# Rework of the graph-attention kernel's accumulator layout, LayerNorm tail, projection bias rows and setup ordering

A Trainium2 kernel in raw Bass, reviewed for correctness before it was run.

## The reference

~~~python
import numpy as np
import jax
import jax.numpy as jnp
def _softmax(x, axis=-1):
    return jax.nn.softmax(x, axis=axis)
def _gelu(x):
    return jax.nn.gelu(x, approximate=True)
def _silu(x):
    return jax.nn.silu(x)
def _sigmoid(x):
    return jax.nn.sigmoid(x)
def _layernorm(x, axis=-1, eps=1e-05):
    m = jnp.mean(x, axis=axis, keepdims=True)
    v = jnp.var(x, axis=axis, keepdims=True)
    return (x - m) / jnp.sqrt(v + eps)
def _scatter_add(tgt, idx, src, axis=0):
    return tgt.at[idx].add(src)
def _segment_sum(src, seg, n):
    return jax.ops.segment_sum(src, seg, n)
kernel_name = 'mk_gnn_resnorm_d1_gnn_r8_220b8f'
def setup_inputs(seed: int=0):
    np.random.seed(seed)
    _w = jnp.asarray
    def _rec_inputs():
        import jax
        import jax.numpy as jnp
        _gk = jax.random.key(seed)
        x = -0.0005121 + 1.001 * jax.random.normal(jax.random.fold_in(_gk, 1), (6250, 64), jnp.float32)
        _s = jax.random.randint(jax.random.fold_in(_gk, 2), (100000,), 0, 6250, jnp.int32)
        _d = jax.random.randint(jax.random.fold_in(_gk, 3), (100000,), 0, 6250, jnp.int32)
        _loop = jnp.arange(6250, dtype=jnp.int32)
        src = jnp.concatenate([_s, _d, _loop])
        dst = jnp.concatenate([_d, _s, _loop])
        _o = jnp.argsort(dst, stable=True)
        src = src[_o]
        dst = dst[_o]
        edge_attr_64 = -8.16379e-05 + 0.999858 * jax.random.normal(jax.random.fold_in(_gk, 11), (206250, 64), jnp.float32)
        return (x, src, dst, edge_attr_64)
    x, src, dst, edge_attr_64 = _rec_inputs()
    def _L0_gnn_setup():
        import jax, jax.numpy as jnp
        import numpy as np
        N = 6250
        EG = 200000
        IN = 64
        OUT = 64
        H = 4
        D = OUT // H
        key = jax.random.key(seed)
        ks = jax.random.split(key, 12)
        s = 1.0 / np.sqrt(IN)
        return {'x': jax.random.normal(ks[0], (N, IN), jnp.float32), 'edge_attr': jax.random.normal(ks[1], (EG, IN), jnp.float32), 'edge_index': jax.random.randint(ks[2], (2, EG), 0, N, jnp.int32), 'Wq': jax.random.uniform(ks[3], (OUT, IN), jnp.float32, -s, s), 'bq': jax.random.uniform(ks[4], (OUT,), jnp.float32, -s, s), 'Wk': jax.random.uniform(ks[5], (OUT, IN), jnp.float32, -s, s), 'bk': jax.random.uniform(ks[6], (OUT,), jnp.float32, -s, s), 'We': jax.random.uniform(ks[7], (OUT, IN), jnp.float32, -s, s), 'be': jax.random.uniform(ks[8], (OUT,), jnp.float32, -s, s), 'Wv': jax.random.uniform(ks[9], (OUT, IN), jnp.float32, -s, s), 'bv': jax.random.uniform(ks[10], (OUT,), jnp.float32, -s, s)}
    _L0_gnn_all = _L0_gnn_setup()
    _L0_gnn_in = {k: v for k, v in _L0_gnn_all.items() if k in ('Wq', 'bq', 'Wk', 'bk', 'We', 'be', 'Wv', 'bv')}
    del _L0_gnn_all
    return {'x': x, 'src': src, 'dst': dst, 'edge_attr_64': edge_attr_64, 'L0_gnn_Wq': _L0_gnn_in['Wq'], 'L0_gnn_bq': _L0_gnn_in['bq'], 'L0_gnn_Wk': _L0_gnn_in['Wk'], 'L0_gnn_bk': _L0_gnn_in['bk'], 'L0_gnn_We': _L0_gnn_in['We'], 'L0_gnn_be': _L0_gnn_in['be'], 'L0_gnn_Wv': _L0_gnn_in['Wv'], 'L0_gnn_bv': _L0_gnn_in['bv']}
def reference(x, src, dst, edge_attr_64, L0_gnn_Wq, L0_gnn_bq, L0_gnn_Wk, L0_gnn_bk, L0_gnn_We, L0_gnn_be, L0_gnn_Wv, L0_gnn_bv):
    import jax
    import jax.numpy as jnp
    def _L0_gnn_ref(x, edge_attr, edge_index, Wq, bq, Wk, bk, We, be, Wv, bv):
        import jax, jax.numpy as jnp
        import numpy as np
        N = 6250
        EG = 200000
        IN = 64
        OUT = 64
        H = 4
        D = OUT // H
        n = x.shape[0]
        Qh = (x @ Wq.T + bq).reshape(n, H, D)
        Kh = (x @ Wk.T + bk).reshape(n, H, D)
        Vh = (x @ Wv.T + bv).reshape(n, H, D)
        Ee = (edge_attr @ We.T + be).reshape(-1, H, D)
        src = edge_index[0]
        dst = edge_index[1]
        score = (Kh[src] * Qh[dst] * (1.0 / np.sqrt(D)) * Ee).sum(-1)
        score = jnp.exp(jnp.clip(score, -5.0, 5.0))
        msg = Vh[src] * score[..., None]
        wV = jax.ops.segment_sum(msg, dst, num_segments=n)
        return wV.reshape(n, H * D)
    edge_index = jnp.stack([src, dst])
    x = _layernorm(x + _L0_gnn_ref(x, edge_attr_64, edge_index, L0_gnn_Wq, L0_gnn_bq, L0_gnn_Wk, L0_gnn_bk, L0_gnn_We, L0_gnn_be, L0_gnn_Wv, L0_gnn_bv), axis=-1)
    return x
_drawn_inputs = setup_inputs
def setup_inputs(seed=0):
    import zlib
    import numpy as np
    out = dict(_drawn_inputs(seed))
    spreads = {}
    factors = {'L0_gnn_bq': 2.919}
    for name, (base, spread) in spreads.items():
        noise = np.random.default_rng([zlib.crc32(name.encode()), seed]).standard_normal(out[name].shape)
        drawn = base * np.exp(spread * noise) if base else spread * noise
        out[name] = jnp.asarray(drawn.astype(out[name].dtype))
    for name, factor in factors.items():
        out[name] = (out[name] * factor).astype(out[name].dtype)
    return out
~~~

## The kernel before

This version passed the check below.

~~~python
from contextlib import ExitStack
import concourse.bass as bass
from concourse import mybir
F32 = mybir.dt.float32
BF16 = mybir.dt.bfloat16
I32 = mybir.dt.int32
ALU = mybir.AluOpType
ACT = mybir.ActivationFunctionType
AX_X = mybir.AxisListType.X
ds = bass.ds
P = 128
N = 6250
E = 206250
F = 64
H = 4
D = F // H
CLIP = 5.0
EPS = 1e-5
W = 64
T = 8
PAIRS = T // 2
TILES = -(-E // P)
G = -(-TILES // T)
LAST_PAIRS = (TILES - (G - 1) * T + 1) // 2
SLOTS = 4
EARLY = 3
ITERS = (G - 1) // SLOTS
NT = -(-N // P)
NPAD = NT * P
PASSES = -(-NPAD // W)
BASE_MAX = NPAD - W
CH = 7
CHUNKS = NT // CH
GPAD = (ITERS + 2) * SLOTS
assert CHUNKS * CH == NT and PASSES * W == NPAD and N < NPAD
assert ITERS * SLOTS < G <= GPAD and TILES % 2 == 0
def gnn_kernel(nc, xT, x_by_node, w_kvq, We_t, be_row, src_tab, dst_tab, dst_first, attr, out):
    ctx = ExitStack()
    with ctx:
        def sb(name, shape, dt):
            return ctx.enter_context(nc.sbuf_tensor(name, shape, dt))
        def ps(name, shape, dt):
            return ctx.enter_context(nc.psum_tensor(name, shape, dt))
        def sem(name):
            return ctx.enter_context(nc.semaphore(name))
        kv_table = nc.dram_tensor("kv_table", [NPAD, 2 * F], F32, kind="Internal").ap()
        q_table = nc.dram_tensor("q_table", [NPAD, 3 * F], BF16, kind="Internal").ap()
        xT_sb = sb("xT_sb", [F + 1, NPAD], F32)
        w_sb = sb("w_sb", [F + 1, 3 * F], F32)
        kv_stage = sb("kv_stage", [P, NT, 2 * F], F32)
        q_stage = sb("q_stage", [P, NT, 3, F], BF16)
        q_rest = sb("q_rest", [P, 2, CH, F], F32)
        acc = sb("acc", [P, NPAD], F32)
        src_sb = sb("src_sb", [P, GPAD * T], I32)
        dst_i = sb("dst_i", [P, G, T], I32)
        dst_rel = sb("dst_rel", [P, G, T], F32)
        first_i = sb("first_i", [P, G], I32)
        base_f = sb("base_f", [P, G], F32)
        base_i = sb("base_i", [P, G], I32)
        limits = sb("limits", [P, 2], F32)
        limits_all = sb("limits_all", [P, 2], F32)
        flags = sb("flags", [P, 4], F32)
        passes_i = sb("passes_i", [P, 1], I32)
        iota_i = sb("iota_i", [P, W], I32)
        ident = sb("ident", [P, P], F32)
        fold = sb("fold", [P, F], F32)
        fold_c = sb("fold_c", [P, F], F32)
        ones = sb("ones", [P, P], F32)
        be_sb = sb("be_sb", [P, T, F], F32)
        we_sb = sb("we_sb", [P, 2 * F], F32)
        idx = sb("idx", [P, SLOTS, T], I32)
        kv = sb("kv", [P, SLOTS, T, 2 * F], F32)
        attr_sb = sb("attr_sb", [P, SLOTS, PAIRS * P], F32)
        q_win = sb("q_win", [P, SLOTS, 2, 3, F], BF16)
        onehot = sb("onehot", [P, 2, T, W], F32)
        onehot_t = sb("onehot_t", [P, PAIRS, P], BF16)
        kq = sb("kq", [P, T, F], F32)
        kqe = sb("kqe", [P, T, F], F32)
        score = sb("score", [P, T * H], F32)
        score_c = sb("score_c", [P, T * H], F32)
        msg = sb("msg", [P, 2, T, F], F32)
        sq_sb = sb("sq_sb", [P, 2, CH, F], F32)
        y_sb = sb("y_sb", [P, NT, F], F32)
        var = sb("var", [P, NT], F32)
        var_e = sb("var_e", [P, NT], F32)
        std = sb("std", [P, NT], F32)
        rstd = sb("rstd", [P, NT], F32)
        ee_ps = [ps(f"ee_ps{i}", [P, T, F], F32) for i in range(2)]
        qe_ps = [ps(f"qe_ps{i}", [P, T, F], F32) for i in range(2)]
        oht_ps = ps("oht_ps", [P, PAIRS, P], F32)
        sum_ps = ps("sum_ps", [P, 4, P], F32)
        iota_bank = ps("iota_bank", [P, 512], F32)
        exp_bank = ps("exp_bank", [P, T, F], F32)
        iota_ps = iota_bank[:, 0:W]
        p_ps = exp_bank[:].rearrange("p a b -> p (a b)")[:, 0:T * H]
        kv_banks = [ee_ps[0], ee_ps[1], qe_ps[0], qe_ps[1]]
        q_banks = [oht_ps, sum_ps]
        def bank(b, n):
            return b[:].rearrange("p a b -> p (a b)")[:, 0:n]
        w_loaded = sem("w_loaded")
        x_loaded = [sem(f"x_loaded{i}") for i in range(CHUNKS)]
        dst_loaded = sem("dst_loaded")
        src_loaded = sem("src_loaded")
        we_loaded = sem("we_loaded")
        acc_loaded = sem("acc_loaded")
        acc_zeroed = sem("acc_zeroed")
        idx_set = sem("idx_set")
        consts_zeroed = sem("consts_zeroed")
        ident_zeroed = sem("ident_zeroed")
        ident_set = sem("ident_set")
        iota_set = sem("iota_set")
        wq_scaled = sem("wq_scaled")
        kv_computed = sem("kv_computed")
        kv_staged = sem("kv_staged")
        q_computed = sem("q_computed")
        q_part0 = sem("q_part0")
        q_rested = sem("q_rested")
        q_part1 = sem("q_part1")
        q_staged = sem("q_staged")
        kv_stored = sem("kv_stored")
        q_stored = sem("q_stored")
        dst_step = sem("dst_step")
        limits_set = sem("limits_set")
        limits_joined = sem("limits_joined")
        h_centered = sem("h_centered")
        squared = sem("squared")
        var_summed = sem("var_summed")
        eps_added = sem("eps_added")
        std_rooted = sem("std_rooted")
        rstd_made = sem("rstd_made")
        y_done = sem("y_done")
        y_stored = sem("y_stored")
        attr_loaded = [sem(f"attr_loaded{j}") for j in range(SLOTS)]
        q_loaded = [sem(f"q_loaded{j}") for j in range(SLOTS)]
        kv_gathered = [sem(f"kv_gathered{j}") for j in range(SLOTS)]
        slot_ready = sem("slot_ready")
        gathers_begun = sem("gathers_begun")
        onehot_made = sem("onehot_made")
        ee_made = sem("ee_made")
        onehot_turned = sem("onehot_turned")
        onehot_t_made = sem("onehot_t_made")
        qe_made = sem("qe_made")
        kq_made = sem("kq_made")
        kqe_made = sem("kqe_made")
        score_summed = sem("score_summed")
        score_clipped = sem("score_clipped")
        exp_made = sem("exp_made")
        msg_made = sem("msg_made")
        sums_made = sem("sums_made")
        acc_added = sem("acc_added")
        window_moved = sem("window_moved")
        pass_sems = range(attr_loaded[0].num, window_moved.num + 1)
        assert len(pass_sems) == 3 * SLOTS + 16
        def pairs_of(g):
            return LAST_PAIRS if isinstance(g, int) and g == G - 1 else PAIRS
        def gather(pool, g, slot):
            for t in range(2 * pairs_of(g)):
                pool.indirect_dma_start(
                    out=kv[:, slot, t, :], out_offset=None, in_=kv_table,
                    in_offset=bass.IndirectOffsetOnAxis(ap=idx[:, slot, t:t + 1], axis=0))\
                    .then_inc(kv_gathered[slot], 16)
        def copy_indices(dve, g, slot):
            return dve.tensor_copy(idx[:, slot, :], src_sb[:, ds(g * T, T)])
        with nc.Block() as block:
            @block.sync
            def _(sp):
                sp.dma_start(w_sb[:, :], w_kvq).then_inc(w_loaded, 16)
                for c in range(CHUNKS):
                    cols = slice(c * CH * P, (c + 1) * CH * P)
                    sp.dma_start(xT_sb[:, cols], xT[:, cols]).then_inc(x_loaded[c], 16)
                kv_rows = kv_table.rearrange("(p t) f -> p t f", t=NT)
                q_rows = q_table.rearrange("(p t) (s f) -> p t s f", t=NT, s=3)
                for c in range(CHUNKS):
                    sp.wait_ge(kv_staged, 2 * (c + 1))
                    sp.dma_start(kv_rows[:, c * CH:(c + 1) * CH, :],
                                 kv_stage[:, c * CH:(c + 1) * CH, :]).then_inc(kv_stored, 16)
                sp.wait_ge(acc_zeroed, 1)
                sp.dma_start(acc[0:F, :], x_by_node).then_inc(acc_loaded, 16)
                for c in range(CHUNKS):
                    sp.wait_ge(q_staged, c + 1)
                    sp.dma_start(q_rows[:, c * CH:(c + 1) * CH, :, :],
                                 q_stage[:, c * CH:(c + 1) * CH, :, :]).then_inc(q_stored, 16)
                sp.wait_ge(we_loaded, 16 * 3)
                sp.wait_ge(acc_loaded, 16)
                sp.wait_ge(q_stored, 16 * CHUNKS)
            @block.gpsimd
            def _(pool):
                pool.memset(we_sb[:, :], 0.0).then_inc(consts_zeroed, 1)
                pool.memset(be_sb[:, :, :], 0.0).then_inc(consts_zeroed, 1)
                pool.memset(q_win[:, :, :, :, :], 0.0).then_inc(consts_zeroed, 1)
                pool.memset(ones[:, :], 1.0).then_inc(consts_zeroed, 1)
                pool.memset(ident[:, :], 0.0).then_inc(ident_zeroed, 1)
                pool.wait_ge(ident_zeroed, 1)
                pool.affine_select(out=ident[:, :], in_=ident[:, :], compare_op=ALU.not_equal, fill=1.0,
                                   base=0, pattern=[[-1, P]], channel_multiplier=1).then_inc(ident_set, 1)
                pool.iota(iota_i[:, :], pattern=[[1, W]], base=0, channel_multiplier=0).then_inc(iota_set, 1)
                pool.memset(acc[:, :], 0.0).then_inc(acc_zeroed, 1)
                pool.wait_ge(limits_set, 2)
                pool.partition_all_reduce(limits_all[:, :], limits[:, :], P,
                                          bass.bass_isa.ReduceOp.max).then_inc(limits_joined, 1)
                pool.wait_ge(idx_set, SLOTS)
                pool.wait_ge(kv_stored, 16 * CHUNKS)
                for g in range(EARLY):
                    gather(pool, g, g)
            @block.tensor
            def _(pe):
                pe.wait_ge(w_loaded, 16)
                for c in range(CHUNKS):
                    pe.wait_ge(x_loaded[c], 16)
                    if c >= 2:
                        pe.wait_ge(kv_staged, 2 * (c - 1))
                    for k in range(CH):
                        t = c * CH + k
                        b = kv_banks[2 * (c % 2) + k // 4]
                        mm = pe.matmul(bank(b, 512)[:, (k % 4) * 2 * F:(k % 4 + 1) * 2 * F],
                                       xT_sb[:, t * P:(t + 1) * P], w_sb[:, 0:2 * F], start=True, stop=True)
                        if k == 3 or k == CH - 1:
                            mm.then_inc(kv_computed, 1)
                pe.wait_ge(wq_scaled, 1)
                for c in range(CHUNKS):
                    if c >= 2:
                        pe.wait_ge(q_rested, c - 1)
                    for k in range(CH):
                        t = c * CH + k
                        mm = pe.matmul(bank(q_banks[c % 2], 512)[:, k * F:(k + 1) * F],
                                       xT_sb[:, t * P:(t + 1) * P], w_sb[:, 2 * F:3 * F], start=True, stop=True)
                    mm.then_inc(q_computed, 1)
            @block.scalar
            def _(act):
                act.dma_start(dst_i[:, :, :], dst_tab).then_inc(dst_loaded, 16)
                act.dma_start(first_i[:, :], dst_first).then_inc(dst_loaded, 16)
                act.dma_start(src_sb[:, :], src_tab).then_inc(src_loaded, 16)
                act.wait_ge(consts_zeroed, 4)
                act.dma_start(we_sb[0:F, 0:F], We_t).then_inc(we_loaded, 16)
                act.dma_start(we_sb[F:2 * F, F:2 * F], We_t).then_inc(we_loaded, 16)
                act.dma_start(be_sb[0:1, :, :], be_row.unsqueeze(1).to_broadcast([1, T, F])).then_inc(we_loaded, 16)
                for c in range(CHUNKS):
                    for half, n in ((0, 4), (1, CH - 4)):
                        act.wait_ge(kv_computed, 2 * c + half + 1)
                        a = c * CH + 4 * half
                        act.copy(kv_stage[:, a:a + n, :],
                                 bank(kv_banks[2 * (c % 2) + half], n * 2 * F)
                                 .rearrange("p (t f) -> p t f", f=2 * F)).then_inc(kv_staged, 1)
                for c in range(CHUNKS):
                    cols = slice(c * CH, (c + 1) * CH)
                    act.wait_ge(q_computed, c + 1)
                    act.copy(q_stage[:, cols, 0, :], bank(q_banks[c % 2], CH * F)
                             .rearrange("p (t f) -> p t f", f=F)).then_inc(q_part0, 1)
                    act.wait_ge(q_rested, c + 1)
                    act.copy(q_stage[:, cols, 1, :], q_rest[:, c % 2, :, :]).then_inc(q_part1, 1)
            @block.vector
            def _(dve):
                dve.wait_ge(w_loaded, 16)
                dve.tensor_scalar(w_sb[:, 2 * F:3 * F], w_sb[:, 2 * F:3 * F], float(D) ** -0.5, None,
                                  ALU.mult).then_inc(wq_scaled, 1)
                dve.wait_ge(iota_set, 1)
                dve.tensor_copy(iota_ps, iota_i[:, :]).then_inc(dst_step, 1)
                dve.wait_ge(ident_set, 1)
                dve.tensor_tensor(fold[:, :], ident[:, 0:F], ident[:, F:2 * F], ALU.add).then_inc(dst_step, 1)
                dve.wait_ge(dst_step, 2)
                dve.tensor_scalar(fold_c[:, :], fold[:, :], -1.0 / F, None, ALU.add).then_inc(dst_step, 1)
                dve.wait_ge(src_loaded, 16)
                for j in range(SLOTS):
                    copy_indices(dve, j, j).then_inc(idx_set, 1)
                dve.wait_ge(dst_loaded, 32)
                dve.tensor_scalar(base_f[:, :], first_i[:, :], float(BASE_MAX), None, ALU.min).then_inc(dst_step, 1)
                dve.wait_ge(dst_step, 4)
                base_b = base_f[:, :].unsqueeze(2).to_broadcast([P, G, T])
                dve.tensor_tensor(dst_rel[:, :, :], dst_i[:, :, :], base_b, ALU.subtract).then_inc(dst_step, 1)
                dve.wait_ge(dst_step, 5)
                rel = dst_rel[:, :, :].rearrange("p g t -> p (g t)")
                dve.tensor_reduce(limits[:, 0:1], rel, AX_X, ALU.max).then_inc(limits_set, 1)
                dve.tensor_reduce(limits[:, 1:2], rel, AX_X, ALU.min, negate=True).then_inc(limits_set, 1)
                dve.wait_ge(limits_joined, 1)
                dve.tensor_scalar(flags[:, 0:1], limits_all[:, 0:1], float(W - 1), None, ALU.is_gt)\
                   .then_inc(dst_step, 1)
                dve.tensor_scalar(flags[:, 1:2], limits_all[:, 1:2], 0.0, None, ALU.is_gt).then_inc(dst_step, 1)
                dve.wait_ge(dst_step, 7)
                dve.tensor_tensor(flags[:, 2:3], flags[:, 0:1], flags[:, 1:2], ALU.max).then_inc(dst_step, 1)
                dve.wait_ge(dst_step, 8)
                dve.tensor_scalar(flags[:, 3:4], flags[:, 2:3], -1.0, 1.0, ALU.mult, ALU.add).then_inc(dst_step, 1)
                dve.tensor_scalar(passes_i[:, :], flags[:, 2:3], float(PASSES - 1), 1.0, ALU.mult, ALU.add)\
                   .then_inc(dst_step, 1)
                dve.wait_ge(dst_step, 10)
                dve.tensor_scalar(base_i[:, :], base_f[:, :], flags[:, 3:4], None, ALU.mult).then_inc(dst_step, 1)
                dve.scalar_tensor_tensor(out=dst_rel[:, :, :], in0=base_b, scalar=flags[:, 2:3],
                                         in1=dst_rel[:, :, :], op0=ALU.mult, op1=ALU.add).then_inc(dst_step, 1)
                dve.wait_ge(dst_step, 12)
                for c in range(CHUNKS):
                    cols = slice(c * CH, (c + 1) * CH)
                    dve.wait_ge(q_part0, c + 1)
                    dve.tensor_tensor(q_rest[:, c % 2, :, :],
                                      bank(q_banks[c % 2], CH * F).rearrange("p (t f) -> p t f", f=F),
                                      q_stage[:, cols, 0, :], ALU.subtract).then_inc(q_rested, 1)
                    dve.wait_ge(q_part1, c + 1)
                    dve.tensor_tensor(q_stage[:, cols, 2, :], q_rest[:, c % 2, :, :],
                                      q_stage[:, cols, 1, :], ALU.subtract).then_inc(q_staged, 1)
        passes = nc.values_load(passes_i[0:1, 0:1], min_val=1, max_val=PASSES)
        with nc.Fori(0, passes) as this_pass:
            with nc.Block() as block:
                @block.sync
                def _(sp):
                    def load(g, slot):
                        n = pairs_of(g) * P
                        sp.dma_start(attr_sb[:, slot, 0:n], attr[ds(g, 1), :, 0:n].rearrange("o p n -> (o p) n"))\
                          .then_inc(attr_loaded[slot], 16)
                        base = sp.value_load(base_i[0:1, ds(g, 1)], min_val=0, max_val=BASE_MAX)
                        rows = q_table[ds(base, W), :].rearrange("n (s f) -> n s f", s=3)
                        sp.dma_start(q_win[0:W, slot, 0, :, :], rows).then_inc(q_loaded[slot], 16)
                        sp.dma_start(q_win[W:2 * W, slot, 1, :, :], rows).then_inc(q_loaded[slot], 16)
                    def load_next(g, slot):
                        sp.wait_ge(ee_made, g - SLOTS + 1)
                        sp.wait_ge(qe_made, g - SLOTS + 1)
                        load(g, slot)
                    for j in range(SLOTS):
                        load(j, j)
                    with sp.Fori(0, ITERS - 1) as i:
                        for j in range(SLOTS):
                            load_next(i * SLOTS + (SLOTS + j), j)
                    for g in range(ITERS * SLOTS, G):
                        load_next(g, g % SLOTS)
                @block.gpsimd
                def _(pool):
                    def gather_next(g, slot):
                        pool.wait_ge(slot_ready, g - SLOTS + 1)
                        pool.sem_inc(gathers_begun, 1)
                        gather(pool, g, slot)
                    with pool.If(this_pass > 0):
                        for g in range(EARLY):
                            gather(pool, g, g)
                    for g in range(EARLY, SLOTS):
                        gather(pool, g, g)
                    with pool.Fori(0, ITERS - 1) as i:
                        for j in range(SLOTS):
                            gather_next(i * SLOTS + (SLOTS + j), j)
                    for g in range(ITERS * SLOTS, G):
                        gather_next(g, g % SLOTS)
                @block.tensor
                def _(pe):
                    def edges_and_onehot(g, slot, turn):
                        n = pairs_of(g)
                        pe.wait_ge(attr_loaded[slot], 16 * (turn + 1))
                        ee = bank(ee_ps[slot % 2], n * P)
                        pe.matmul(ee, ones[:, :], be_sb[:, 0:2 * n, :].rearrange("p t f -> p (t f)"),
                                  start=True, stop=False)
                        for k in range(n):
                            mm = pe.matmul(ee[:, k * P:(k + 1) * P], attr_sb[:, slot, k * P:(k + 1) * P],
                                           we_sb[:, :], start=False, stop=(k == n - 1))
                        mm.then_inc(ee_made, 1)
                        pe.wait_ge(onehot_made, g + 1)
                        for k in range(n):
                            mm = pe.transpose(oht_ps[:, k, :],
                                              onehot[:, slot % 2, 2 * k:2 * k + 2, :].rearrange("p t w -> p (t w)"),
                                              ident[:, :])
                        mm.then_inc(onehot_turned, 1)
                    def fetch_q(g, slot, turn):
                        n = pairs_of(g)
                        pe.wait_ge(q_loaded[slot], 32 * (turn + 1))
                        pe.wait_ge(onehot_t_made, g + 1)
                        for k in range(n):
                            for s in range(3):
                                mm = pe.matmul(bank(qe_ps[slot % 2], n * P)[:, k * P:(k + 1) * P],
                                               onehot_t[:, k, :], q_win[:, slot, :, s, :],
                                               start=(s == 0), stop=(s == 2))
                        mm.then_inc(qe_made, 1)
                    def sum_messages(g, slot):
                        n = pairs_of(g)
                        pe.wait_ge(msg_made, g + 1)
                        for k in range(n):
                            mm = pe.matmul(sum_ps[:, slot % 2, :],
                                           msg[:, slot % 2, 2 * k:2 * k + 2, :].rearrange("p t f -> p (t f)"),
                                           onehot[:, slot % 2, 2 * k:2 * k + 2, :].rearrange("p t w -> p (t w)"),
                                           start=(k == 0), stop=(k == n - 1))
                        mm.then_inc(sums_made, 1)
                    def step(g, slot, ahead, ahead_slot, ahead_turn):
                        if ahead is not None:
                            edges_and_onehot(ahead, ahead_slot, ahead_turn)
                        sum_messages(g, slot)
                        if ahead is not None:
                            fetch_q(ahead, ahead_slot, ahead_turn)
                    edges_and_onehot(0, 0, 0)
                    fetch_q(0, 0, 0)
                    with pe.Fori(0, ITERS) as i:
                        for j in range(SLOTS):
                            step(i * SLOTS + j, j, i * SLOTS + (j + 1), (j + 1) % SLOTS, i + (j + 1) // SLOTS)
                    for g in range(ITERS * SLOTS, G):
                        a = g + 1 if g + 1 < G else None
                        step(g, g % SLOTS, a, (g + 1) % SLOTS, (g + 1) // SLOTS)
                @block.scalar
                def _(act):
                    def keep_onehot(g):
                        n = pairs_of(g)
                        act.wait_ge(onehot_turned, g + 1)
                        act.copy(onehot_t[:, 0:n, :], oht_ps[:, 0:n, :]).then_inc(onehot_t_made, 1)
                    def step(g, ahead):
                        n = 2 * pairs_of(g) * H
                        act.wait_ge(score_clipped, g + 1)
                        act.activation(p_ps[:, 0:n], score_c[:, 0:n], ACT.Exp).then_inc(exp_made, 1)
                        if ahead is not None:
                            keep_onehot(ahead)
                    keep_onehot(0)
                    with act.Fori(0, ITERS) as i:
                        for j in range(SLOTS):
                            step(i * SLOTS + j, i * SLOTS + (j + 1))
                    for g in range(ITERS * SLOTS, G):
                        step(g, g + 1 if g + 1 < G else None)
                @block.vector
                def _(dve):
                    def make_onehot(g, slot):
                        n = 2 * pairs_of(g)
                        dve.tensor_tensor(onehot[:, slot % 2, 0:n, :],
                                          iota_ps.unsqueeze(1).to_broadcast([P, n, W]),
                                          dst_rel[:, ds(g, 1), 0:n].rearrange("p o t -> p (o t)")
                                          .unsqueeze(2).to_broadcast([P, n, W]),
                                          ALU.is_equal).then_inc(onehot_made, 1)
                    def step(g, slot, turn, ahead, next_indices):
                        n = 2 * pairs_of(g)
                        dve.wait_ge(kv_gathered[slot], 16 * T * (turn + 1) if n == T else 16 * (T * turn + n))
                        dve.wait_ge(qe_made, g + 1)
                        dve.tensor_tensor(kq[:, 0:n, :], kv[:, slot, 0:n, 0:F], qe_ps[slot % 2][:, 0:n, :],
                                          ALU.mult).then_inc(kq_made, 1)
                        dve.wait_ge(kq_made, g + 1)
                        dve.wait_ge(ee_made, g + 1)
                        dve.tensor_tensor(kqe[:, 0:n, :], kq[:, 0:n, :], ee_ps[slot % 2][:, 0:n, :],
                                          ALU.mult).then_inc(kqe_made, 1)
                        dve.wait_ge(kqe_made, g + 1)
                        dve.tensor_reduce(score[:, 0:n * H],
                                          kqe[:, 0:n, :].rearrange("p t (h d) -> p (t h) d", d=D),
                                          AX_X, ALU.add).then_inc(score_summed, 1)
                        dve.wait_ge(score_summed, g + 1)
                        dve.tensor_scalar(score_c[:, 0:n * H], score[:, 0:n * H], -CLIP, CLIP,
                                          ALU.max, ALU.min).then_inc(score_clipped, 1)
                        if ahead is not None:
                            make_onehot(ahead, (slot + 1) % SLOTS)
                        dve.wait_ge(exp_made, g + 1)
                        dve.tensor_tensor(msg[:, slot % 2, 0:n, :].rearrange("p t (h d) -> p t h d", d=D),
                                          kv[:, slot, 0:n, F:2 * F].rearrange("p t (h d) -> p t h d", d=D),
                                          p_ps[:, 0:n * H].rearrange("p (t h) -> p t h", h=H)
                                          .unsqueeze(3).to_broadcast([P, n, H, D]),
                                          ALU.mult).then_inc(msg_made, 1)
                        if next_indices is not None:
                            dve.wait_ge(msg_made, g + 1)
                            copy_indices(dve, next_indices, slot).then_inc(slot_ready, 1)
                        base = dve.value_load(base_i[0:1, ds(g, 1)], min_val=0, max_val=BASE_MAX)
                        nodes = ds(base, W)
                        dve.wait_ge(sums_made, g + 1)
                        dve.tensor_tensor(acc[0:F, nodes], acc[0:F, nodes], sum_ps[0:F, slot % 2, 0:W], ALU.add)
                        dve.tensor_tensor(acc[F:2 * F, nodes], acc[F:2 * F, nodes],
                                          sum_ps[F:2 * F, slot % 2, W:2 * W], ALU.add).then_inc(acc_added, 1)
                        dve.wait_ge(acc_added, g + 1)
                    make_onehot(0, 0)
                    with dve.Fori(0, ITERS) as i:
                        for j in range(SLOTS):
                            step(i * SLOTS + j, j, i, i * SLOTS + (j + 1), i * SLOTS + (SLOTS + j))
                    for g in range(ITERS * SLOTS, G):
                        step(g, g % SLOTS, g // SLOTS, g + 1 if g + 1 < G else None, None)
                    dve.tensor_scalar(iota_ps, iota_ps, float(W), None, ALU.add).then_inc(window_moved, 1)
                    dve.tensor_scalar(base_i[:, :], base_i[:, :], float(W), None, ALU.add).then_inc(window_moved, 1)
                    for j in range(SLOTS):
                        copy_indices(dve, j, j).then_inc(window_moved, 1)
                    dve.wait_ge(window_moved, 2 + SLOTS)
            nc.all_engine_barrier(sems_to_clear=pass_sems)
        with nc.Block() as block:
            h_banks = [bank(b, CH * F).rearrange("p (t f) -> p t f", f=F) for b in (
                ee_ps[0], ee_ps[1], qe_ps[0], qe_ps[1], oht_ps, sum_ps, exp_bank)]
            assert len(h_banks) == CHUNKS
            @block.tensor
            def _(pe):
                for c in range(CHUNKS):
                    for k in range(CH):
                        mm = pe.matmul(h_banks[c][:, k, :], acc[:, c * CH + k:NPAD:NT], fold_c[:, :],
                                       start=True, stop=True)
                    mm.then_inc(h_centered, 1)
            @block.scalar
            def _(act):
                def square(c):
                    act.wait_ge(h_centered, c + 1)
                    if c >= 2:
                        act.wait_ge(var_summed, c - 1)
                    act.activation(sq_sb[:, c % 2, :, :], h_banks[c], ACT.Square).then_inc(squared, 1)
                square(0)
                for c in range(CHUNKS):
                    if c + 1 < CHUNKS:
                        square(c + 1)
                    act.wait_ge(eps_added, c + 1)
                    act.activation(std[:, c * CH:(c + 1) * CH], var_e[:, c * CH:(c + 1) * CH], ACT.Sqrt)\
                       .then_inc(std_rooted, 1)
            @block.vector
            def _(dve):
                def variance(c):
                    cols = slice(c * CH, (c + 1) * CH)
                    dve.wait_ge(squared, c + 1)
                    dve.tensor_reduce(var[:, cols], sq_sb[:, c % 2, :, :], AX_X, ALU.add).then_inc(var_summed, 1)
                    dve.wait_ge(var_summed, c + 1)
                    dve.tensor_scalar(var_e[:, cols], var[:, cols], 1.0 / F, EPS, ALU.mult, ALU.add)\
                       .then_inc(eps_added, 1)
                variance(0)
                for c in range(CHUNKS):
                    cols = slice(c * CH, (c + 1) * CH)
                    if c + 1 < CHUNKS:
                        variance(c + 1)
                    dve.wait_ge(std_rooted, c + 1)
                    dve.reciprocal(rstd[:, cols], std[:, cols]).then_inc(rstd_made, 1)
                    dve.wait_ge(rstd_made, c + 1)
                    dve.tensor_tensor(y_sb[:, cols, :], h_banks[c],
                                      rstd[:, cols].unsqueeze(2).to_broadcast([P, CH, F]),
                                      ALU.mult).then_inc(y_done, 1)
            @block.sync
            def _(sp):
                for c in range(CHUNKS):
                    cols = slice(c * CH, (c + 1) * CH)
                    sp.wait_ge(y_done, c + 1)
                    sp.dma_start(out[:, cols, :], y_sb[:, cols, :]).then_inc(y_stored, 16)
                sp.wait_ge(y_stored, 16 * CHUNKS)
def kernel(x, src, dst, edge_attr_64, L0_gnn_Wq, L0_gnn_bq, L0_gnn_Wk, L0_gnn_bk, L0_gnn_We, L0_gnn_be,
           L0_gnn_Wv, L0_gnn_bv):
    import numpy as np
    import concourse.bacc as bacc
    from concourse.bass_utils import run_bass_kernel_spmd
    x, src, dst, edge_attr = (np.asarray(a) for a in (x, src, dst, edge_attr_64))
    Wq, bq, Wk, bk, We, be, Wv, bv = (np.asarray(a) for a in (
        L0_gnn_Wq, L0_gnn_bq, L0_gnn_Wk, L0_gnn_bk, L0_gnn_We, L0_gnn_be, L0_gnn_Wv, L0_gnn_bv))
    x_padded = np.zeros((NPAD, F), x.dtype)
    x_padded[:N] = x
    x_by_node = np.ascontiguousarray(x_padded.T)
    xT = np.ascontiguousarray(x_padded.reshape(P, NT, F).transpose(2, 1, 0)).reshape(F, NPAD)
    xT = np.concatenate([xT, np.ones((1, NPAD), x.dtype)], 0)
    w_kvq = np.concatenate([np.concatenate([Wk.T, Wv.T, Wq.T], 1), np.concatenate([bk, bv, bq])[None]], 0)
    def by_tile(a, fill, groups):
        padded = np.full(groups * T * P, fill, a.dtype)
        padded[:E] = a
        return np.ascontiguousarray(padded.reshape(groups * T, P).T)
    src_tab = by_tile(src, 0, GPAD)
    dst_tab = by_tile(dst, N, G).reshape(P, G, T)
    dst_first = np.ascontiguousarray(np.broadcast_to(dst[::T * P][None, :], (P, G)))
    attr = np.zeros((G * T * P, F), edge_attr.dtype)
    attr[:E] = edge_attr
    attr = np.ascontiguousarray(attr.reshape(G, PAIRS, 2, P, F).transpose(0, 2, 4, 1, 3)).reshape(G, 2 * F, PAIRS * P)
    arrays = {
        "xT": xT, "x_by_node": x_by_node, "w_kvq": np.ascontiguousarray(w_kvq), "We_t": np.ascontiguousarray(We.T),
        "be_row": np.ascontiguousarray(be[None, :]), "src_tab": src_tab, "dst_tab": dst_tab,
        "dst_first": dst_first, "attr": attr,
    }
    nc = bacc.Bacc("TRN2", target_bir_lowering=False, num_devices=1)
    args = [nc.dram_tensor(name, a.shape, mybir.dt.from_np(a.dtype), kind="ExternalInput").ap()
            for name, a in arrays.items()]
    out = nc.dram_tensor("out", (P, NT, F), F32, kind="ExternalOutput").ap()
    gnn_kernel(nc, *args, out)
    r = run_bass_kernel_spmd(nc, [arrays], core_ids=[0])
    return r.results[0]["out"].reshape(NPAD, F)[:N]
~~~

## The change

The revision keeps one 64-partition accumulator, sums each edge tile's messages with its own 64×64 matmul, and drops the two-half layout with its fold matrix. The tail transposes the accumulator into PSUM. VectorE then centres the rows explicitly, ScalarE squares and takes roots, and GpSimd does the final scaling. The projections use a full 128-row contraction, with ones written on chip and zero-padded weights. Setup is reordered so that the index load, the first gathers and the q split do not wait for the limits reduction.

~~~diff
--- before.py
+++ after.py
@@ -22,9 +22,9 @@
 TILES = -(-E // P)
 G = -(-TILES // T)
 LAST_PAIRS = (TILES - (G - 1) * T + 1) // 2
 SLOTS = 4
-EARLY = 3
+EARLY = 2
 ITERS = (G - 1) // SLOTS
 NT = -(-N // P)
 NPAD = NT * P
 PASSES = -(-NPAD // W)
@@ -44,14 +44,14 @@
         def sem(name):
             return ctx.enter_context(nc.semaphore(name))
         kv_table = nc.dram_tensor("kv_table", [NPAD, 2 * F], F32, kind="Internal").ap()
         q_table = nc.dram_tensor("q_table", [NPAD, 3 * F], BF16, kind="Internal").ap()
-        xT_sb = sb("xT_sb", [F + 1, NPAD], F32)
-        w_sb = sb("w_sb", [F + 1, 3 * F], F32)
+        xT_sb = sb("xT_sb", [P, NPAD], F32)
+        w_sb = sb("w_sb", [P, 3 * F], F32)
         kv_stage = sb("kv_stage", [P, NT, 2 * F], F32)
         q_stage = sb("q_stage", [P, NT, 3, F], BF16)
         q_rest = sb("q_rest", [P, 2, CH, F], F32)
-        acc = sb("acc", [P, NPAD], F32)
+        acc = sb("acc", [F, NPAD], F32)
         src_sb = sb("src_sb", [P, GPAD * T], I32)
         dst_i = sb("dst_i", [P, G, T], I32)
         dst_rel = sb("dst_rel", [P, G, T], F32)
         first_i = sb("first_i", [P, G], I32)
@@ -62,10 +62,8 @@
         flags = sb("flags", [P, 4], F32)
         passes_i = sb("passes_i", [P, 1], I32)
         iota_i = sb("iota_i", [P, W], I32)
         ident = sb("ident", [P, P], F32)
-        fold = sb("fold", [P, F], F32)
-        fold_c = sb("fold_c", [P, F], F32)
         ones = sb("ones", [P, P], F32)
         be_sb = sb("be_sb", [P, T, F], F32)
         we_sb = sb("we_sb", [P, 2 * F], F32)
         idx = sb("idx", [P, SLOTS, T], I32)
@@ -80,8 +78,11 @@
         score_c = sb("score_c", [P, T * H], F32)
         msg = sb("msg", [P, 2, T, F], F32)
         sq_sb = sb("sq_sb", [P, 2, CH, F], F32)
         y_sb = sb("y_sb", [P, NT, F], F32)
+        c_sb = sb("c_sb", [P, NT, F], F32)
+        h_sum = sb("h_sum", [P, NT], F32)
+        neg_mean = sb("neg_mean", [P, NT], F32)
         var = sb("var", [P, NT], F32)
         var_e = sb("var_e", [P, NT], F32)
         std = sb("std", [P, NT], F32)
         rstd = sb("rstd", [P, NT], F32)
@@ -102,9 +103,9 @@
         dst_loaded = sem("dst_loaded")
         src_loaded = sem("src_loaded")
         we_loaded = sem("we_loaded")
         acc_loaded = sem("acc_loaded")
-        acc_zeroed = sem("acc_zeroed")
+        ones_set = sem("ones_set")
         idx_set = sem("idx_set")
         consts_zeroed = sem("consts_zeroed")
         ident_zeroed = sem("ident_zeroed")
         ident_set = sem("ident_set")
@@ -121,8 +122,11 @@
         q_stored = sem("q_stored")
         dst_step = sem("dst_step")
         limits_set = sem("limits_set")
         limits_joined = sem("limits_joined")
+        h_turned = sem("h_turned")
+        h_summed = sem("h_summed")
+        mean_made = sem("mean_made")
         h_centered = sem("h_centered")
         squared = sem("squared")
         var_summed = sem("var_summed")
         eps_added = sem("eps_added")
@@ -166,17 +170,16 @@
             def _(sp):
                 sp.dma_start(w_sb[:, :], w_kvq).then_inc(w_loaded, 16)
                 for c in range(CHUNKS):
                     cols = slice(c * CH * P, (c + 1) * CH * P)
-                    sp.dma_start(xT_sb[:, cols], xT[:, cols]).then_inc(x_loaded[c], 16)
+                    sp.dma_start(xT_sb[0:F, cols], xT[:, cols]).then_inc(x_loaded[c], 16)
                 kv_rows = kv_table.rearrange("(p t) f -> p t f", t=NT)
                 q_rows = q_table.rearrange("(p t) (s f) -> p t s f", t=NT, s=3)
                 for c in range(CHUNKS):
                     sp.wait_ge(kv_staged, 2 * (c + 1))
                     sp.dma_start(kv_rows[:, c * CH:(c + 1) * CH, :],
                                  kv_stage[:, c * CH:(c + 1) * CH, :]).then_inc(kv_stored, 16)
-                sp.wait_ge(acc_zeroed, 1)
-                sp.dma_start(acc[0:F, :], x_by_node).then_inc(acc_loaded, 16)
+                sp.dma_start(acc[:, :], x_by_node).then_inc(acc_loaded, 16)
                 for c in range(CHUNKS):
                     sp.wait_ge(q_staged, c + 1)
                     sp.dma_start(q_rows[:, c * CH:(c + 1) * CH, :, :],
                                  q_stage[:, c * CH:(c + 1) * CH, :, :]).then_inc(q_stored, 16)
@@ -193,21 +196,21 @@
                 pool.wait_ge(ident_zeroed, 1)
                 pool.affine_select(out=ident[:, :], in_=ident[:, :], compare_op=ALU.not_equal, fill=1.0,
                                    base=0, pattern=[[-1, P]], channel_multiplier=1).then_inc(ident_set, 1)
                 pool.iota(iota_i[:, :], pattern=[[1, W]], base=0, channel_multiplier=0).then_inc(iota_set, 1)
-                pool.memset(acc[:, :], 0.0).then_inc(acc_zeroed, 1)
-                pool.wait_ge(limits_set, 2)
-                pool.partition_all_reduce(limits_all[:, :], limits[:, :], P,
-                                          bass.bass_isa.ReduceOp.max).then_inc(limits_joined, 1)
                 pool.wait_ge(idx_set, SLOTS)
                 pool.wait_ge(kv_stored, 16 * CHUNKS)
                 for g in range(EARLY):
                     gather(pool, g, g)
+                pool.wait_ge(limits_set, 2)
+                pool.partition_all_reduce(limits_all[:, :], limits[:, :], P,
+                                          bass.bass_isa.ReduceOp.max).then_inc(limits_joined, 1)
             @block.tensor
             def _(pe):
                 pe.wait_ge(w_loaded, 16)
                 for c in range(CHUNKS):
                     pe.wait_ge(x_loaded[c], 16)
+                    pe.wait_ge(ones_set, c + 1)
                     if c >= 2:
                         pe.wait_ge(kv_staged, 2 * (c - 1))
                     for k in range(CH):
                         t = c * CH + k
@@ -226,11 +229,12 @@
                                        xT_sb[:, t * P:(t + 1) * P], w_sb[:, 2 * F:3 * F], start=True, stop=True)
                     mm.then_inc(q_computed, 1)
             @block.scalar
             def _(act):
+                act.wait_ge(x_loaded[CHUNKS // 2], 16)
+                act.dma_start(src_sb[:, :], src_tab).then_inc(src_loaded, 16)
                 act.dma_start(dst_i[:, :, :], dst_tab).then_inc(dst_loaded, 16)
                 act.dma_start(first_i[:, :], dst_first).then_inc(dst_loaded, 16)
-                act.dma_start(src_sb[:, :], src_tab).then_inc(src_loaded, 16)
                 act.wait_ge(consts_zeroed, 4)
                 act.dma_start(we_sb[0:F, 0:F], We_t).then_inc(we_loaded, 16)
                 act.dma_start(we_sb[F:2 * F, F:2 * F], We_t).then_inc(we_loaded, 16)
                 act.dma_start(be_sb[0:1, :, :], be_row.unsqueeze(1).to_broadcast([1, T, F])).then_inc(we_loaded, 16)
@@ -249,44 +253,28 @@
                     act.wait_ge(q_rested, c + 1)
                     act.copy(q_stage[:, cols, 1, :], q_rest[:, c % 2, :, :]).then_inc(q_part1, 1)
             @block.vector
             def _(dve):
+                for c in range(CHUNKS):
+                    dve.memset(xT_sb[F:P, c * CH * P:(c + 1) * CH * P], 1.0).then_inc(ones_set, 1)
                 dve.wait_ge(w_loaded, 16)
                 dve.tensor_scalar(w_sb[:, 2 * F:3 * F], w_sb[:, 2 * F:3 * F], float(D) ** -0.5, None,
                                   ALU.mult).then_inc(wq_scaled, 1)
                 dve.wait_ge(iota_set, 1)
                 dve.tensor_copy(iota_ps, iota_i[:, :]).then_inc(dst_step, 1)
                 dve.wait_ge(ident_set, 1)
-                dve.tensor_tensor(fold[:, :], ident[:, 0:F], ident[:, F:2 * F], ALU.add).then_inc(dst_step, 1)
-                dve.wait_ge(dst_step, 2)
-                dve.tensor_scalar(fold_c[:, :], fold[:, :], -1.0 / F, None, ALU.add).then_inc(dst_step, 1)
                 dve.wait_ge(src_loaded, 16)
                 for j in range(SLOTS):
                     copy_indices(dve, j, j).then_inc(idx_set, 1)
                 dve.wait_ge(dst_loaded, 32)
                 dve.tensor_scalar(base_f[:, :], first_i[:, :], float(BASE_MAX), None, ALU.min).then_inc(dst_step, 1)
-                dve.wait_ge(dst_step, 4)
+                dve.wait_ge(dst_step, 2)
                 base_b = base_f[:, :].unsqueeze(2).to_broadcast([P, G, T])
                 dve.tensor_tensor(dst_rel[:, :, :], dst_i[:, :, :], base_b, ALU.subtract).then_inc(dst_step, 1)
-                dve.wait_ge(dst_step, 5)
+                dve.wait_ge(dst_step, 3)
                 rel = dst_rel[:, :, :].rearrange("p g t -> p (g t)")
                 dve.tensor_reduce(limits[:, 0:1], rel, AX_X, ALU.max).then_inc(limits_set, 1)
                 dve.tensor_reduce(limits[:, 1:2], rel, AX_X, ALU.min, negate=True).then_inc(limits_set, 1)
-                dve.wait_ge(limits_joined, 1)
-                dve.tensor_scalar(flags[:, 0:1], limits_all[:, 0:1], float(W - 1), None, ALU.is_gt)\
-                   .then_inc(dst_step, 1)
-                dve.tensor_scalar(flags[:, 1:2], limits_all[:, 1:2], 0.0, None, ALU.is_gt).then_inc(dst_step, 1)
-                dve.wait_ge(dst_step, 7)
-                dve.tensor_tensor(flags[:, 2:3], flags[:, 0:1], flags[:, 1:2], ALU.max).then_inc(dst_step, 1)
-                dve.wait_ge(dst_step, 8)
-                dve.tensor_scalar(flags[:, 3:4], flags[:, 2:3], -1.0, 1.0, ALU.mult, ALU.add).then_inc(dst_step, 1)
-                dve.tensor_scalar(passes_i[:, :], flags[:, 2:3], float(PASSES - 1), 1.0, ALU.mult, ALU.add)\
-                   .then_inc(dst_step, 1)
-                dve.wait_ge(dst_step, 10)
-                dve.tensor_scalar(base_i[:, :], base_f[:, :], flags[:, 3:4], None, ALU.mult).then_inc(dst_step, 1)
-                dve.scalar_tensor_tensor(out=dst_rel[:, :, :], in0=base_b, scalar=flags[:, 2:3],
-                                         in1=dst_rel[:, :, :], op0=ALU.mult, op1=ALU.add).then_inc(dst_step, 1)
-                dve.wait_ge(dst_step, 12)
                 for c in range(CHUNKS):
                     cols = slice(c * CH, (c + 1) * CH)
                     dve.wait_ge(q_part0, c + 1)
                     dve.tensor_tensor(q_rest[:, c % 2, :, :],
@@ -294,8 +282,23 @@
                                       q_stage[:, cols, 0, :], ALU.subtract).then_inc(q_rested, 1)
                     dve.wait_ge(q_part1, c + 1)
                     dve.tensor_tensor(q_stage[:, cols, 2, :], q_rest[:, c % 2, :, :],
                                       q_stage[:, cols, 1, :], ALU.subtract).then_inc(q_staged, 1)
+                dve.wait_ge(limits_joined, 1)
+                dve.tensor_scalar(flags[:, 0:1], limits_all[:, 0:1], float(W - 1), None, ALU.is_gt)\
+                   .then_inc(dst_step, 1)
+                dve.tensor_scalar(flags[:, 1:2], limits_all[:, 1:2], 0.0, None, ALU.is_gt).then_inc(dst_step, 1)
+                dve.wait_ge(dst_step, 5)
+                dve.tensor_tensor(flags[:, 2:3], flags[:, 0:1], flags[:, 1:2], ALU.max).then_inc(dst_step, 1)
+                dve.wait_ge(dst_step, 6)
+                dve.tensor_scalar(flags[:, 3:4], flags[:, 2:3], -1.0, 1.0, ALU.mult, ALU.add).then_inc(dst_step, 1)
+                dve.tensor_scalar(passes_i[:, :], flags[:, 2:3], float(PASSES - 1), 1.0, ALU.mult, ALU.add)\
+                   .then_inc(dst_step, 1)
+                dve.wait_ge(dst_step, 8)
+                dve.tensor_scalar(base_i[:, :], base_f[:, :], flags[:, 3:4], None, ALU.mult).then_inc(dst_step, 1)
+                dve.scalar_tensor_tensor(out=dst_rel[:, :, :], in0=base_b, scalar=flags[:, 2:3],
+                                         in1=dst_rel[:, :, :], op0=ALU.mult, op1=ALU.add).then_inc(dst_step, 1)
+                dve.wait_ge(dst_step, 10)
         passes = nc.values_load(passes_i[0:1, 0:1], min_val=1, max_val=PASSES)
         with nc.Fori(0, passes) as this_pass:
             with nc.Block() as block:
                 @block.sync
@@ -363,15 +366,13 @@
                                                onehot_t[:, k, :], q_win[:, slot, :, s, :],
                                                start=(s == 0), stop=(s == 2))
                         mm.then_inc(qe_made, 1)
                     def sum_messages(g, slot):
-                        n = pairs_of(g)
+                        n = 2 * pairs_of(g)
                         pe.wait_ge(msg_made, g + 1)
-                        for k in range(n):
-                            mm = pe.matmul(sum_ps[:, slot % 2, :],
-                                           msg[:, slot % 2, 2 * k:2 * k + 2, :].rearrange("p t f -> p (t f)"),
-                                           onehot[:, slot % 2, 2 * k:2 * k + 2, :].rearrange("p t w -> p (t w)"),
-                                           start=(k == 0), stop=(k == n - 1))
+                        for t in range(n):
+                            mm = pe.matmul(sum_ps[0:F, slot % 2, 0:W], msg[:, slot % 2, t, :],
+                                           onehot[:, slot % 2, t, :], start=(t == 0), stop=(t == n - 1))
                         mm.then_inc(sums_made, 1)
                     def step(g, slot, ahead, ahead_slot, ahead_turn):
                         if ahead is not None:
                             edges_and_onehot(ahead, ahead_slot, ahead_turn)
@@ -443,11 +444,10 @@
                             copy_indices(dve, next_indices, slot).then_inc(slot_ready, 1)
                         base = dve.value_load(base_i[0:1, ds(g, 1)], min_val=0, max_val=BASE_MAX)
                         nodes = ds(base, W)
                         dve.wait_ge(sums_made, g + 1)
-                        dve.tensor_tensor(acc[0:F, nodes], acc[0:F, nodes], sum_ps[0:F, slot % 2, 0:W], ALU.add)
-                        dve.tensor_tensor(acc[F:2 * F, nodes], acc[F:2 * F, nodes],
-                                          sum_ps[F:2 * F, slot % 2, W:2 * W], ALU.add).then_inc(acc_added, 1)
+                        dve.tensor_tensor(acc[:, nodes], acc[:, nodes], sum_ps[0:F, slot % 2, 0:W],
+                                          ALU.add).then_inc(acc_added, 1)
                         dve.wait_ge(acc_added, g + 1)
                     make_onehot(0, 0)
                     with dve.Fori(0, ITERS) as i:
                         for j in range(SLOTS):
@@ -467,45 +467,52 @@
             @block.tensor
             def _(pe):
                 for c in range(CHUNKS):
                     for k in range(CH):
-                        mm = pe.matmul(h_banks[c][:, k, :], acc[:, c * CH + k:NPAD:NT], fold_c[:, :],
-                                       start=True, stop=True)
-                    mm.then_inc(h_centered, 1)
+                        mm = pe.transpose(h_banks[c][:, k, :], acc[:, c * CH + k:NPAD:NT], ident[0:F, 0:F])
+                    mm.then_inc(h_turned, 1)
             @block.scalar
             def _(act):
-                def square(c):
+                for c in range(CHUNKS):
+                    cols = slice(c * CH, (c + 1) * CH)
                     act.wait_ge(h_centered, c + 1)
                     if c >= 2:
                         act.wait_ge(var_summed, c - 1)
-                    act.activation(sq_sb[:, c % 2, :, :], h_banks[c], ACT.Square).then_inc(squared, 1)
-                square(0)
-                for c in range(CHUNKS):
-                    if c + 1 < CHUNKS:
-                        square(c + 1)
+                    act.activation(sq_sb[:, c % 2, :, :], c_sb[:, cols, :], ACT.Square).then_inc(squared, 1)
                     act.wait_ge(eps_added, c + 1)
-                    act.activation(std[:, c * CH:(c + 1) * CH], var_e[:, c * CH:(c + 1) * CH], ACT.Sqrt)\
-                       .then_inc(std_rooted, 1)
+                    act.activation(std[:, cols], var_e[:, cols], ACT.Sqrt).then_inc(std_rooted, 1)
             @block.vector
             def _(dve):
-                def variance(c):
+                def center(c):
+                    cols = slice(c * CH, (c + 1) * CH)
+                    dve.wait_ge(h_turned, c + 1)
+                    dve.tensor_reduce(h_sum[:, cols], h_banks[c], AX_X, ALU.add).then_inc(h_summed, 1)
+                    dve.wait_ge(h_summed, c + 1)
+                    dve.tensor_scalar(neg_mean[:, cols], h_sum[:, cols], -1.0 / F, None, ALU.mult).then_inc(mean_made, 1)
+                    dve.wait_ge(mean_made, c + 1)
+                    dve.tensor_tensor(c_sb[:, cols, :], h_banks[c],
+                                      neg_mean[:, cols].unsqueeze(2).to_broadcast([P, CH, F]),
+                                      ALU.add).then_inc(h_centered, 1)
+                center(0)
+                for c in range(CHUNKS):
                     cols = slice(c * CH, (c + 1) * CH)
                     dve.wait_ge(squared, c + 1)
                     dve.tensor_reduce(var[:, cols], sq_sb[:, c % 2, :, :], AX_X, ALU.add).then_inc(var_summed, 1)
                     dve.wait_ge(var_summed, c + 1)
                     dve.tensor_scalar(var_e[:, cols], var[:, cols], 1.0 / F, EPS, ALU.mult, ALU.add)\
                        .then_inc(eps_added, 1)
-                variance(0)
-                for c in range(CHUNKS):
-                    cols = slice(c * CH, (c + 1) * CH)
                     if c + 1 < CHUNKS:
-                        variance(c + 1)
+                        center(c + 1)
                     dve.wait_ge(std_rooted, c + 1)
                     dve.reciprocal(rstd[:, cols], std[:, cols]).then_inc(rstd_made, 1)
-                    dve.wait_ge(rstd_made, c + 1)
-                    dve.tensor_tensor(y_sb[:, cols, :], h_banks[c],
-                                      rstd[:, cols].unsqueeze(2).to_broadcast([P, CH, F]),
-                                      ALU.mult).then_inc(y_done, 1)
+            @block.gpsimd
+            def _(pool):
+                for c in range(CHUNKS):
+                    cols = slice(c * CH, (c + 1) * CH)
+                    pool.wait_ge(rstd_made, c + 1)
+                    pool.tensor_tensor(y_sb[:, cols, :], c_sb[:, cols, :],
+                                       rstd[:, cols].unsqueeze(2).to_broadcast([P, CH, F]),
+                                       ALU.mult).then_inc(y_done, 1)
             @block.sync
             def _(sp):
                 for c in range(CHUNKS):
                     cols = slice(c * CH, (c + 1) * CH)
@@ -523,10 +530,11 @@
     x_padded = np.zeros((NPAD, F), x.dtype)
     x_padded[:N] = x
     x_by_node = np.ascontiguousarray(x_padded.T)
     xT = np.ascontiguousarray(x_padded.reshape(P, NT, F).transpose(2, 1, 0)).reshape(F, NPAD)
-    xT = np.concatenate([xT, np.ones((1, NPAD), x.dtype)], 0)
-    w_kvq = np.concatenate([np.concatenate([Wk.T, Wv.T, Wq.T], 1), np.concatenate([bk, bv, bq])[None]], 0)
+    w_kvq = np.zeros((P, 3 * F), Wk.dtype)
+    w_kvq[:F] = np.concatenate([Wk.T, Wv.T, Wq.T], 1)
+    w_kvq[F] = np.concatenate([bk, bv, bq])
     def by_tile(a, fill, groups):
         padded = np.full(groups * T * P, fill, a.dtype)
         padded[:E] = a
         return np.ascontiguousarray(padded.reshape(groups * T, P).T)
@@ -536,9 +544,9 @@
     attr = np.zeros((G * T * P, F), edge_attr.dtype)
     attr[:E] = edge_attr
     attr = np.ascontiguousarray(attr.reshape(G, PAIRS, 2, P, F).transpose(0, 2, 4, 1, 3)).reshape(G, 2 * F, PAIRS * P)
     arrays = {
-        "xT": xT, "x_by_node": x_by_node, "w_kvq": np.ascontiguousarray(w_kvq), "We_t": np.ascontiguousarray(We.T),
+        "xT": xT, "x_by_node": x_by_node, "w_kvq": w_kvq, "We_t": np.ascontiguousarray(We.T),
         "be_row": np.ascontiguousarray(be[None, :]), "src_tab": src_tab, "dst_tab": dst_tab,
         "dst_first": dst_first, "attr": attr,
     }
     nc = bacc.Bacc("TRN2", target_bir_lowering=False, num_devices=1)
~~~

## The check

The check is the build for the chip, then a run in the instruction-level simulator with its race detector on. The run must end, and the outputs must be finite and agree with the reference within bounds. The ways it can end:

A. it passes
B. a data race: two accesses to the same memory (SBUF, PSUM or DRAM) that nothing orders, a PSUM bank conflict among them
C. a semaphore race: a wait that different increments can meet, or an increment or clear that is not ordered with a wait and can change what the wait sees
D. deadlock or hang: instructions wait on each other for ever, whether the build finds the cycle, the simulator stops, or the run times out
E. NaN or inf turns up in an output or on the way
F. wrong values: finite, but they differ from the reference by more than the check allows
G. a read of memory that was never written or still holds another tile's data, or an access out of bounds
H. the build refuses the kernel: no space, an operand or instruction that the hardware rules do not allow, or a check of the builder such as low-precision accumulation
I. the chip stops the program with an error

## The review, before the run

**Setup block, circular waits.** Pool now runs `gather` for two groups before `wait_ge(limits_set, 2)` and the all-reduce. Its earlier waits need `idx_set` (VectorE, after `src_loaded`) and `kv_stored` (sync, from ScalarE's copies). None of these needs `limits_joined`. VectorE waits for `limits_joined` only after the q loop, and that loop depends on PE, on ScalarE and, through ScalarE's `wait_ge(consts_zeroed, 4)`, on the memsets at the head of Pool's stream. PE's `wq_scaled` and `ones_set` come from the head of VectorE's stream. ScalarE's new `wait_ge(x_loaded[CHUNKS // 2], 16)` depends on an unconditional sync DMA. No cycle.

**`dst_step` counts.** iota copy 1, `base_f` 2 (wait 2), `dst_rel` 3 (wait 3), two flags 5 (wait 5), max 6 (wait 6), `flags[3]` and `passes_i` 8 (wait 8), `base_i` and `dst_rel` 10 (wait 10). Every wait equals the full count issued so far.

**Projection operands.** DMA writes `xT_sb[0:F]` and VectorE writes `xT_sb[F:P]`; the partitions are disjoint. PE waits for both `x_loaded[c]` and `ones_set >= c + 1`. Host `w_kvq` is 128 rows: weights, bias at row 64, zeros below. The 63 extra ones rows therefore add nothing, and no row is left unwritten.

**EARLY = 2.** Slots 0 and 1 are gathered in setup, slots 2 and 3 in the pass. The `If(this_pass > 0)` branch uses the same constant. Each slot still gets 8 × 16 per turn, against `16 * T * (turn + 1)`, except in the last group, which gets 4 × 16 against `16 * (T * turn + n)`.

**`pass_sems`.** The new semaphores are allocated before `attr_loaded`, so the cleared range keeps its 28 members.

**`sum_ps`.** For each group PE issues 8 matmuls (4 in the last) into `[0:F, slot % 2, 0:W]`, with `start` on the first only. Both halves share a bank, but PE cannot start group g+1 until `msg_made` reaches g+2. VectorE issues that after `wait_ge(acc_added, g + 1)`, so the read of group g is finished. There are no overlapping accumulation groups and no bank collision.

**`acc`.** It is `[64, NPAD]`, wholly written by the `x_by_node` DMA, so the removed memset is not needed. Sync waits for `acc_loaded` before the block ends. Successive windows overlap, but each update is followed by a wait on `acc_added`.

**Tail transposes.** `acc[:, s:6272:49]` gives 128 columns for every s from 0 to 48. Input [64,128] and identity [64,64] give [128,64] in fp32, matching `h_banks[c][:, k, :]`. The seven chunks use seven banks, so PE never writes the bank VectorE is reading. `h_turned` rides on the last transpose of each chunk.

**Tail chain.** `center(c)` waits on each of its own intermediates. ScalarE squares after `h_centered`, VectorE reduces after `squared`, ScalarE roots after `eps_added`, VectorE inverts after `std_rooted`. `center(c + 1)` is issued before the wait on `std_rooted`, so ScalarE's next square can proceed. Reuse of `sq_sb` two chunks later is guarded by `var_summed >= c - 1`.

**Pool's read of `c_sb`.** This looks doubtful, because Pool waits only for `rstd_made`. The write increments `h_centered`, ScalarE waits for it and increments `squared`, and VectorE waits for that before the chain to the reciprocal. The order is transitive. Pool's operands are all SBUF, as the Trainium skill's page "GPSIMD Engine Reference" requires. Sync stores after `y_done`.

**Space.** Tensors total about 195.5 thousand bytes per partition. The skill's page "SBUF — State Buffer" gives about 208 KiB usable, so the added `c_sb` fits.

**Numerics.** Centring in fp32, biased variance, epsilon inside the root, and a reciprocal match the reference. Sorted destinations average 33 edges per node, so 1024 edges span about 31 nodes, inside the 64-wide window.

Least trust goes to the rectangular transpose with its strided stationary operand, and next to the all-reduce placed after in-flight gathers. The shapes agree in the first, and the second shares no memory with the gathers.

A 90%, B 3%, C 1%, D 1%, E 0.5%, F 1.5%, G 0.5%, H 2%, I 0.5%.

Forecast: A.

## The result

The version passed the check.

## Which parts matter

Each of these was run through the same check:

- the change without its part at lines 274 to 449 (from `dve.wait_ge(limits_joined, 1)`) of the kernel before: was refused by the build ("IndexError: slice (Some(64), Some(128), None) for dimension 0 is out of range [0, 64] for [64, 6272] /   line 559, in kernel: gnn_kernel(nc, *args, out) /   line 410, in gnn_kernel: @block.vector")

## Why

The run passed, so each ordering below held in the simulator. Apart from the one left-out part described below, the reasons come from reading the code.

**`dst_step`.** Dropping the two fold instructions removed two increments, and every later wait was renumbered. The issued counts are iota copy 1, `base_f` 2, `dst_rel` 3, flags 5, maximum 6, `flags[3]` and `passes_i` 8, `base_i` and `dst_rel` 10. The waits are 2, 3, 5, 6, 8 and 10. Had the old `dve.wait_ge(dst_step, 4)` stayed after `base_f`, VectorE would have waited for 4 with only 2 issued. No other engine increments this semaphore, so that would be a hang (not run).

**Projection rows.** DMA fills `xT_sb[0:F, cols]` and VectorE fills `xT_sb[F:P, ...]`. PE waits on both, the new line being `pe.wait_ge(ones_set, c + 1)`. Without it, PE could read ones rows not yet written. The numbers stay right because `w_kvq` starts from `np.zeros((P, 3 * F), ...)` and only row F holds the biases. The same biases in all 64 lower rows would be added 64 times (not run).

**Accumulator.** `acc` is now 64 partitions, and `sp.dma_start(acc[:, :], x_by_node)` writes all of it, so the memset is not needed. VectorE's update must shrink with it. The variant without the part at lines 274 to 449 was refused with "slice (Some(64), Some(128), None) for dimension 0 is out of range [0, 64] for [64, 6272]". The old `acc[F:2 * F, nodes]` add cannot live beside the new shape.

That refusal settles only this coupling. By count, the same variant also kept the old `dve.wait_ge(dst_step, 7)` after only five increments. It would have hung had it been built (not run).

**`sum_ps`.** Eight matmuls per group, four in the last, share one accumulation with `start=(t == 0)`. On a chip, a start on every tile would keep only the last tile's messages (not run). Both halves lie in one bank. PE begins the message sums of group g+1 only after `msg_made` reaches g+2, and VectorE issues that message step after `dve.wait_ge(acc_added, g + 1)`. The read of group g is therefore over.

**Setup order.** Pool's first gathers need `idx_set` and `kv_stored`. Neither leads back to `limits_joined`, so moving the all-reduce behind them makes no cycle. `EARLY` is one constant used in both blocks, so slots 2 and 3 are still gathered in the pass.

**Tail.** PE transposes each chunk into its own bank and VectorE reads it after `h_turned`, so those reads do not meet a write there. Pool reads `c_sb` after `rstd_made` alone. The order still holds through `h_centered`, `squared`, `var_summed`, `eps_added` and `std_rooted`. Waiting on nothing, or on a semaphore that does not follow the write of `c_sb`, would leave the read unordered.

**Not settled.** The evidence says nothing of speed. By the window arithmetic these inputs take one pass, so the 98-pass path is not shown to have run. No part other than the one above was left out and checked.

## On a chip

The pass leaves open how closely the chip's results match the reference. The Trainium skill's page "ScalarE: Activation LUTs" reports measured errors of up to 165 ULP for `Exp` and 58 for `Sqrt` on [1,2), and nothing shown says whether the simulator reproduces them. No chip run and no timing is shown.

## The review in hindsight

The forecast was right, at 90%. Two of its counts held up. The first was the `dst_step` list ending in "Every wait equals the full count issued so far". The second was the step that "PE cannot start group g+1 until `msg_made` reaches g+2", which closes the shared `sum_ps` bank. It also followed Pool's read of `c_sb` through the whole chain instead of stopping at the missing direct wait.

There is one small gap. The review shows that the 64-partition `acc` is fully written, but does not say that no line still indexes its upper half. The left-out part shows that this matters: the old add on `acc[F:2 * F, nodes]` was refused by the build. The diff removes that line, so the conclusion was unaffected.

## What to carry to other kernels

When a buffer loses partitions, search for every slice of the removed half; here one surviving slice was enough for the build to refuse the kernel. When instructions that increment a stepped semaphore are deleted, recount every later wait from the first increment. When work moves to another engine without a direct wait on the producer, write out the semaphore chain link by link before accepting the order.
